# A change to a kernel

A Trainium2 kernel in Tile for eight cores. Each change is traced through the code before it is run; then its result is given, and at the end why.

## The inputs

From the reference program:

~~~python
kernel_name = 'mk_cond_resid_d2_seqx_r4_274de9'
~~~

The reference program's inputs, by name, type and shape, before any split over the cores:

~~~text
x: bfloat16 [4, 512, 512]
cond_2048: bfloat16 [4, 512]
L0_cond_rms_weight: bfloat16 [512]
L0_cond_Wk: bfloat16 [512, 512]
L0_cond_Wo: bfloat16 [512, 512]
L0_cond_ln_gamma: bfloat16 [512]
L0_cond_ln_beta: bfloat16 [512]
L1_cond_ada_w: bfloat16 [512, 3072]
L1_cond_ada_b: bfloat16 [3072]
L1_cond_qkv_w: bfloat16 [512, 6144]
L1_cond_qkv_b: bfloat16 [6144]
L1_cond_out_w: bfloat16 [2048, 512]
L1_cond_out_b: bfloat16 [512]
L1_cond_ffn_w1: bfloat16 [512, 2048]
L1_cond_ffn_b1: bfloat16 [2048]
L1_cond_ffn_w2: bfloat16 [2048, 512]
L1_cond_ffn_b2: bfloat16 [512]
~~~

## The kernel

This version passes the check below.

~~~python
import contextlib
import concourse.bass as bass
import concourse.tile as tile
from concourse import mybir
from concourse.masks import make_identity
from concourse.libnrt import PhysicalAddress, get_dma_mask_from_physical, logical_to_physical_core_id
BF = mybir.dt.bfloat16
F32 = mybir.dt.float32
I32 = mybir.dt.int32
ALU = mybir.AluOpType
ACTF = mybir.ActivationFunctionType
AX = mybir.AxisListType
ET = mybir.EngineType
GROUPS = [list(range(8))]
def input_shard_spec():
    return {"x": (("core_a", "core_b"), None, None)}
def kernel(tc, ins, outs):
    nc = tc.nc
    ins = {k: v[tuple(slice(None) for _ in v.shape)] for k, v in ins.items()}
    x_in = ins["x"]
    cond = ins["cond_2048"]
    out = outs[0]
    xflat = x_in.flatten_outer_dims()
    with (
        tc.sbuf_pool(name="const", bufs=1) as cp,
        tc.sbuf_pool(name="work", bufs=1) as wp,
        tc.psum_pool(name="ps", bufs=1) as pp,
        contextlib.ExitStack() as front,
    ):
        ap = front.enter_context(tc.sbuf_pool(name="ada", bufs=1))
        early = contextlib.ExitStack()
        fp = early.enter_context(tc.sbuf_pool(name="front", bufs=1))
        def psum(tag, shape, dt=F32, bufs=2):
            return pp.tile(shape, dt, name=tag, tag=tag, bufs=bufs)
        coll = contextlib.ExitStack()
        x1T = cp.tile([128, 2, 4, 256], BF, name="x1T")
        send = cp.tile([128, 8, 256], BF, name="send")
        otown = cp.tile([128, 8, 256], BF, name="otown")
        otpeer = cp.tile([128, 8, 256], BF, name="otpeer")
        ev0 = cp.tile([128, 8, 512], BF, name="ev0")
        ev1 = cp.tile([128, 2, 8, 256], BF, name="ev1")
        def swap(dst, src, sem):
            for arm in tc.SwitchCoreId([ET.Pool], n=128):
                me = arm.pa.phys
                pa = PhysicalAddress.from_phys(me ^ 1)
                cc.remote_dma(dst, src, remote_sem=cc.sems[sem], pid=pa.pnc, routing_id=pa.rid,
                              dma_engine_mask=get_dma_mask_from_physical(me, pa.phys))
            cc.wait_inc(cc.sems[sem], 16, acquire=[dst])
        cc = coll.enter_context(tc.collective(replica_groups=GROUPS, shared_outs=[x1T[:], otpeer[:], ev0[:], ev1[:]], sems=8))
        man = contextlib.ExitStack()
        man.enter_context(tc.manual_schedule(engines={ET.PE, ET.DVE, ET.Activation, ET.Pool, ET.SP}))
        ident = cp.tile([128, 128], BF, name="ident")
        ones_f = cp.tile([128, 128], F32, name="ones_f")
        ones_b = cp.tile([1, 128], BF, name="ones_b")
        epsc = cp.tile([128, 1], F32, name="epsc")
        warm = fp.tile([128, 512], BF, name="warm")
        ind = cp.tile([128, 4, 8], BF, name="ind")
        nc.vector.memset(warm[:], 0.0)
        nc.vector.memset(ind[:], 0.0)
        for j in range(4):
            nc.vector.memset(ind[0:64, j, 2 * j : 2 * j + 1], 1.0)
            nc.vector.memset(ind[64:128, j, 2 * j + 1 : 2 * j + 2], 1.0)
        nc.vector.memset(epsc[:], 1e-6)
        nc.vector.memset(ones_f[:], 1.0)
        nc.vector.memset(ones_b[:], 1.0)
        wk_sb = fp.tile([128, 4, 512], BF, name="wk_sb")
        x_all = fp.tile([128, 4, 512], BF, name="x_all")
        wo_sb = fp.tile([128, 4, 512], BF, name="wo_sb")
        x_sb = fp.tile([128, 2, 512], BF, name="x_sb")
        gb = fp.tile([128, 2, 512], BF, name="gb")
        rowsa = cp.tile([36, 128], BF, name="rowsa")
        rowsb = cp.tile([40, 128], BF, name="rowsb")
        biasbc = cp.tile([128, 2, 512], BF, name="biasbc")
        adabrow = cp.tile([1, 2, 512], BF, name="adabrow")
        ada_sb = ap.tile([128, 4, 3072], BF, name="ada_sb")
        qw_sb = cp.tile([128, 4, 3, 1024], BF, name="qw_sb")
        ow_sb = cp.tile([128, 16, 512], BF, name="ow_sb")
        w1_sb = cp.tile([128, 4, 2048], BF, name="w1_sb")
        adav = ins["L1_cond_ada_w"].rearrange("(k p) c -> p k c", p=128)
        qwv = ins["L1_cond_qkv_w"].rearrange("(k p) (s c) -> p k s c", p=128, s=3)
        qkvb = ins["L1_cond_qkv_b"].rearrange("(s a p) -> a s p", s=3, p=128)
        ow = ins["L1_cond_out_w"]
        nc.scalar.dma_start(out=wk_sb[:], in_=ins["L0_cond_Wk"].rearrange("(j p) d -> p j d", p=128))
        nc.scalar.dma_start(out=rowsa[0:4, :], in_=ins["L0_cond_rms_weight"].rearrange("(a p) -> a p", p=128))
        nc.scalar.dma_start(out=rowsa[4:8, :], in_=cond[1, :].rearrange("(a p) -> a p", p=128))
        nc.scalar.dma_start(out=rowsa[12:36, :], in_=ins["L1_cond_ada_b"].rearrange("(a p) -> a p", p=128))
        nc.scalar.preload_act_table_set("natural_log_exp_and_others")
        pid = nc.partition_id(engines=[ET.SP, ET.Pool])
        hh = pid % 2
        bidx = pid // 2
        nc.sync.dma_start(out=x_all[:], in_=xflat.rearrange("(j p) d -> p j d", p=128))
        nc.sync.dma_start(out=rowsa[8:12, :], in_=cond[bass.ds(bidx, 1), :].rearrange("o (a p) -> (o a) p", p=128))
        nc.sync.dma_start(out=wo_sb[:], in_=ins["L0_cond_Wo"].rearrange("(j p) d -> p j d", p=128))
        nc.sync.dma_start(out=x_sb[:], in_=xflat[bass.ds(hh * 256, 256), :].rearrange("(j p) d -> p j d", p=128))
        for j, name in enumerate(("L0_cond_ln_gamma", "L0_cond_ln_beta")):
            nc.sync.dma_start(out=gb[:, j, :], in_=ins[name].unsqueeze(0).to_broadcast([128, 512]))
        nc.sync.dma_start(out=ada_sb[:, :, 0:1024], in_=adav[:, :, 0:1024])
        for s in (2, 0, 1):
            nc.sync.dma_start(out=qw_sb[:, :, s, 0:512], in_=qwv[:, :, s, bass.ds(hh * 1024, 512)])
        make_identity(nc, ident[:])
        for s in range(3):
            nc.gpsimd.dma_start(out=rowsb[8 * s : 8 * s + 8, :], in_=qkvb[bass.ds(hh * 8, 8), s, :])
        nc.gpsimd.dma_start(out=rowsb[24:40, :], in_=ins["L1_cond_ffn_b1"].rearrange("(a p) -> a p", p=128))
        def dummy(n, w=512):
            p = psum("o", [128, 512], bufs=1)
            for _ in range(n):
                nc.tensor.matmul(p[:, 0:w], lhsT=warm[:, 0:128], rhs=warm[:, 0:w], start=True, stop=True)
        wkT = fp.tile([128, 4, 512], BF, name="wkT")
        woT = fp.tile([128, 4, 512], BF, name="woT")
        cols = cp.tile([128, 36], F32, name="cols")
        condc = cp.tile([128, 4], BF, name="condc")
        condbc = cp.tile([128, 4, 128], BF, name="condbc")
        rwq = cp.tile([128, 4], F32, name="rwq")
        blkb = cp.tile([128, 4, 8], BF, name="blkb")
        kst = cp.tile([128, 4, 16], F32, name="kst")
        sm = cp.tile([128, 64], F32, name="sm")
        bw = fp.tile([8, 512], BF, name="bw")
        wl = cp.tile([8, 128], BF, name="wl")
        xb = fp.tile([128, 2, 512], F32, name="xb")
        def wtrans(w_src, w_dst, c):
            pt = psum("tp", [128, 512], BF)
            for j in range(4):
                nc.tensor.transpose(pt[:, j * 128 : (j + 1) * 128], w_src[:, j, c * 128 : (c + 1) * 128], ident[:])
            if c % 2 == 0:
                nc.vector.tensor_copy(w_dst[:, c, :], pt[:])
            else:
                nc.scalar.copy(w_dst[:, c, :], pt[:])
        ksum = fp.tile([128, 16], F32, name="ksum")
        rsx = cp.tile([128, 2], F32, name="rsx")
        bwm = cp.tile([8, 1], F32, name="bwm")
        wlf = fp.tile([8, 128], F32, name="wlf")
        dummy(8)
        for c in range(4):
            wtrans(wk_sb, wkT, c)
        pb = psum("mm", [128, 4, 8])
        for c in range(4):
            for j in range(4):
                nc.tensor.matmul(pb[:, c, :], lhsT=x_all[:, j, c * 128 : (c + 1) * 128], rhs=ind[:, j, :], start=(j == 0), stop=(j == 3))
        nc.vector.tensor_copy(blkb[:], pb[:])
        pc = psum("mm", [128, 36], BF)
        nc.tensor.transpose(pc[:], rowsa[:], ident[0:36, 0:36])
        nc.vector.tensor_copy(cols[:], pc[:])
        nc.vector.tensor_tensor(rwq[:], cols[:, 0:4], cols[:, 4:8], op=ALU.mult)
        dummy(1)
        pk = psum("mm", [128, 4, 8])
        for c in range(4):
            for k in range(4):
                nc.tensor.matmul(pk[:, c, :], lhsT=wkT[:, k, c * 128 : (c + 1) * 128], rhs=blkb[:, k, :], start=(k == 0), stop=(k == 3))
        nc.scalar.activation(kst[:, :, 0:8], pk[:], ACTF.Square)
        nc.vector.tensor_tensor(kst[:, :, 8:16], pk[:], rwq[:].unsqueeze(2).to_broadcast([128, 4, 8]), op=ALU.mult)
        nc.vector.tensor_reduce(ksum[:], kst[:].rearrange("p k n -> p n k"), axis=AX.X, op=ALU.add)
        nc.gpsimd.tensor_copy(condbc[:], cols[:, 8:12].unsqueeze(2).to_broadcast([128, 4, 128]))
        for j in range(2):
            nc.gpsimd.tensor_tensor(xb[:, j, :], x_sb[:, j, :], gb[:, 1, :], op=ALU.add)
        wtrans(wo_sb, woT, 0)
        wtrans(wo_sb, woT, 1)
        dummy(2)
        nc.vector.tensor_reduce(rsx[:, 0:1], x_sb[:, 0, :], axis=AX.X, op=ALU.add)
        ps_ = psum("mm", [128, 16])
        nc.tensor.matmul(ps_[:], lhsT=ones_f[:], rhs=ksum[:], start=True, stop=True)
        nc.scalar.activation(sm[:, 0:8], ps_[:, 0:8], ACTF.Ln, bias=epsc[:], scale=1.0 / 512)
        nc.scalar.activation(sm[:, 32:40], sm[:, 0:8], ACTF.Exp, scale=-0.5)
        wtrans(wo_sb, woT, 2)
        wtrans(wo_sb, woT, 3)
        nc.vector.tensor_tensor(sm[:, 8:16], sm[:, 32:40], ps_[:, 8:16], op=ALU.mult)
        nc.vector.tensor_reduce(sm[:, 16:17], sm[:, 8:16], axis=AX.X, op=ALU.max, negate=True)
        nc.scalar.activation(sm[:, 24:32], sm[:, 8:16], ACTF.Exp, bias=sm[:, 16:17], scale=1.0, accum_out=sm[:, 17:18])
        nc.vector.tensor_reduce(rsx[:, 1:2], x_sb[:, 1, :], axis=AX.X, op=ALU.add)
        nc.vector.tensor_copy(condc[:], cols[:, 8:12])
        nc.vector.reciprocal(sm[:, 18:19], sm[:, 17:18])
        nc.vector.tensor_tensor(sm[0:8, 48:56], sm[0:8, 24:32], ident[0:8, 0:8], op=ALU.mult)
        nc.vector.tensor_reduce(sm[0:8, 19:20], sm[0:8, 48:56], axis=AX.X, op=ALU.add)
        nc.vector.tensor_scalar(wl[:], sm[0:8, 19:20].to_broadcast([8, 128]), sm[0:8, 18:19], None, op0=ALU.mult)
        pbw = psum("mm", [8, 512])
        for k in range(4):
            nc.tensor.matmul(pbw[:], lhsT=blkb[:, k, :], rhs=woT[:, k, :], start=(k == 0), stop=(k == 3))
        nc.scalar.activation(bw[:], pbw[:], ACTF.Identity, accum_out=bwm[:])
        nc.vector.tensor_copy(wlf[:], wl[:])
        px = [psum("s", [128, 512], bufs=3) for j in range(2)]
        pxa = [psum("tp", [128, 512]) for j in range(2)]
        for p in pxa, px:
            for j in range(2):
                nc.tensor.matmul(p[j][:], lhsT=ident[:], rhs=x_sb[:, j, :], start=True, stop=False)
        pm = psum("mm", [128, 1])
        nc.tensor.matmul(pm[:], lhsT=wlf[:], rhs=bwm[:], start=True, stop=True)
        for j in range(2):
            for p in pxa, px:
                nc.tensor.matmul(p[j][:], lhsT=wl[:], rhs=bw[:], start=False, stop=True)
        adac = cp.tile([128, 24], F32, name="adac")
        def ada_cols(c0, n):
            pa = psum("o", [128, 8], bufs=1)
            for c in range(n):
                for k in range(4):
                    nc.tensor.matmul(pa[:, c : c + 1], lhsT=ada_sb[:, k, (c0 + c) * 128 : (c0 + c + 1) * 128], rhs=condc[:, k : k + 1], start=(k == 0), stop=(k == 3))
            nc.vector.tensor_tensor(adac[:, c0 : c0 + n], pa[:, 0:n], cols[:, 12 + c0 : 12 + c0 + n], op=ALU.add)
            nc.vector.tensor_scalar(adac[:, c0 + 4 : c0 + 8], adac[:, c0 + 4 : c0 + 8], 1.0, None, op0=ALU.add)
        x2 = cp.tile([128, 2, 512], F32, name="x2")
        def rstd(dst, tmp, var, scale=1.0):
            nc.scalar.activation(tmp, var, ACTF.Ln, bias=epsc[:], scale=scale)
            nc.scalar.activation(dst, tmp, ACTF.Exp, scale=-0.5)
        def bn(s, src):
            st = wp.tile([128, 6], F32, name="st", tag="st", bufs=4)
            nc.vector.bn_stats(st[:], src)
            nc.vector.bn_aggr(s[:, 0:2], st[:])
        def rsqrt(u, xv, w):
            ui, xi = u.bitcast(I32), xv.bitcast(I32)
            nc.vector.tensor_scalar(ui, xi, 1, None, op0=ALU.logical_shift_right)
            nc.vector.tensor_scalar(ui, ui, -1, 0x5F3759DF, op0=ALU.mult, op1=ALU.add)
            for c in (3.0, 12.0):
                nc.vector.scalar_tensor_tensor(w, u, xv, u, op0=ALU.mult, op1=ALU.mult)
                nc.vector.scalar_tensor_tensor(u, w, c, u, op0=ALU.subtract, op1=ALU.mult)
        def lnstat():
            return wp.tile([128, 8], F32, name="lnst", tag="lnst", bufs=4)
        def ln_norm(s, src):
            xn = wp.tile([128, 512], BF, name="xn", tag="xn", bufs=2)
            nc.vector.tensor_scalar(xn[:], src, s[:, 0:1], s[:, 3:4], op0=ALU.subtract, op1=ALU.mult)
            return xn
        def ln_T(xn, dst, t0, sh, sc):
            for half in range(2):
                pt = psum("tp", [128, 2, 128], BF)
                for c in (0, 1):
                    cc_ = 2 * half + c
                    nc.tensor.transpose(pt[:, c, :], xn[:, cc_ * 128 : (cc_ + 1) * 128], ident[:])
                for c in (0, 1):
                    cc_ = 2 * half + c
                    d = dst[:, cc_, t0 : t0 + 128]
                    if half == 0:
                        nc.vector.tensor_scalar(d, pt[:, c, :], adac[:, sc + cc_ : sc + cc_ + 1], adac[:, sh + cc_ : sh + cc_ + 1], op0=ALU.mult, op1=ALU.add)
                    else:
                        nc.scalar.activation(d, pt[:, c, :], ACTF.Identity, bias=adac[:, sh + cc_ : sh + cc_ + 1], scale=adac[:, sc + cc_ : sc + cc_ + 1])
        nm = cp.tile([128, 16], F32, name="nm")
        nc.vector.tensor_scalar(nm[:, 0:2], rsx[:], pm[:], -1.0 / 512, op0=ALU.add, op1=ALU.mult)
        tt = [wp.tile([128, 512], F32, name="t", tag="t", bufs=2) for j in range(2)]
        sq = fp.tile([128, 512], BF, name="sq")
        for j in range(2):
            nc.scalar.activation(sq[:], pxa[j][:], ACTF.Square, bias=nm[:, j : j + 1], scale=1.0, accum_out=nm[:, 2 + j : 3 + j])
            rstd(nm[:, 6 + j : 7 + j], nm[:, 4 + j : 5 + j], nm[:, 2 + j : 3 + j], 1.0 / 512)
        for j in range(2):
            nc.vector.scalar_tensor_tensor(tt[j][:], px[j][:], nm[:, j : j + 1], gb[:, 0, :], op0=ALU.add, op1=ALU.mult)
        l1 = [lnstat(), lnstat()]
        nc.vector.scalar_tensor_tensor(x2[:, 0, :], tt[0][:], nm[:, 6:7], xb[:, 0, :], op0=ALU.mult, op1=ALU.add, accum_out=nm[:, 8:9])
        nc.vector.scalar_tensor_tensor(x2[:, 1, :], tt[1][:], nm[:, 7:8], xb[:, 1, :], op0=ALU.mult, op1=ALU.add)
        nc.vector.tensor_scalar(l1[0][:, 4:5], nm[:, 8:9], -1.0 / 512, None, op0=ALU.mult)
        nc.vector.tensor_scalar(l1[0][:, 0:1], nm[:, 8:9], 1.0 / 512, None, op0=ALU.mult)
        bn(l1[1], x2[:, 1, :])
        nc.scalar.activation(sq[:], x2[:, 0, :], ACTF.Square, bias=l1[0][:, 4:5], scale=1.0, accum_out=l1[0][:, 5:6])
        rstd(l1[0][:, 3:4], l1[0][:, 2:3], l1[0][:, 5:6], 1.0 / 512)
        rstd(l1[1][:, 3:4], l1[1][:, 2:3], l1[1][:, 1:2])
        ada_cols(0, 8)
        dummy(9)
        xn = [ln_norm(l1[j], x2[:, j, :]) for j in range(2)]
        ln_T(xn[0], x1T[:, 0], 0, 0, 4)
        dummy(2)
        ln_T(xn[1], x1T[:, 0], 128, 0, 4)
        dummy(3)
        pcb = psum("mm", [128, 40], BF)
        nc.tensor.transpose(pcb[:], rowsb[:], ident[0:40, 0:40])
        colsb = cp.tile([128, 40], F32, name="colsb")
        nc.vector.tensor_copy(colsb[:], pcb[:])
        swap(x1T[:, 1], x1T[:, 0], 0)
        for j, name in enumerate(("L1_cond_out_b", "L1_cond_ffn_b2")):
            nc.gpsimd.dma_start(out=biasbc[:, j, :], in_=ins[name].unsqueeze(0).to_broadcast([128, 512]))
        for gi, c0 in ((0, 1024), (1, 2560)):
            nc.gpsimd.dma_start(out=adabrow[:, gi, :], in_=ins["L1_cond_ada_b"][c0 : c0 + 512].unsqueeze(0))
        for s in (2, 0, 1):
            nc.gpsimd.dma_start(out=qw_sb[:, :, s, 512:1024], in_=qwv[:, :, s, bass.ds(hh * 1024 + 512, 512)])
        nc.gpsimd.dma_start(out=ada_sb[:, :, 1024:3072], in_=adav[:, :, 1024:3072])
        nc.gpsimd.dma_start(out=ow_sb[:, 0:8, :], in_=ow[bass.ds(hh * 1024, 1024), :].rearrange("(a p) d -> p a d", p=128))
        nc.gpsimd.dma_start(out=ow_sb[:, 8:16, :], in_=ow[bass.ds((1 - hh) * 1024, 1024), :].rearrange("(a p) d -> p a d", p=128))
        nc.gpsimd.dma_start(out=w1_sb[:], in_=ins["L1_cond_ffn_w1"].rearrange("(k p) c -> p k c", p=128))
        early.close()
        lp = front.enter_context(tc.sbuf_pool(name="late", bufs=1, reuse_waits="tile"))
        w2_sb = lp.tile([128, 16, 512], BF, name="w2_sb")
        nc.gpsimd.dma_start(out=w2_sb[:], in_=ins["L1_cond_ffn_w2"].rearrange("(k p) c -> p k c", p=128))
        man.close()
        gates = cp.tile([128, 2, 512], F32, name="gates")
        def gate_rows(gi):
            c0 = (1024, 2560)[gi]
            pg = psum("s", [128, 512], bufs=3)
            for k in range(4):
                nc.tensor.matmul(pg[:], lhsT=condbc[:, k, :], rhs=ada_sb[:, k, c0 : c0 + 512], start=(k == 0), stop=False)
            nc.tensor.matmul(pg[:], lhsT=ones_b[:], rhs=adabrow[:, gi, :], start=False, stop=True)
            nc.scalar.copy(gates[:, gi, :], pg[:])
        SCALE = 128.0 ** -0.5
        v_sb = cp.tile([128, 2, 4, 512], BF, name="v_sb")
        qT, kT = {}, {}
        def qk_evac(h, s, p):
            t = wp.tile([128, 512], BF, name=f"qk{s}", tag=f"qk{s}", bufs=3)
            b = colsb[:, 8 * s + h : 8 * s + h + 1]
            if s == 0:
                nc.vector.tensor_scalar(t[:], p[:], b, SCALE, op0=ALU.add, op1=ALU.mult)
                qT[h] = t
            else:
                nc.scalar.activation(t[:], p[:], ACTF.Identity, bias=b, scale=1.0)
                kT[h] = t
        def qk(h, s):
            p = psum("mm", [128, 512])
            for k in range(4):
                nc.tensor.matmul(p[:], lhsT=qw_sb[:, k, s, h * 128 : (h + 1) * 128], rhs=x1T[:, :, k, :], start=(k == 0), stop=(k == 3))
            qk_evac(h, s, p)
        def qk_half(h, s, half, p):
            for k in range(4):
                nc.tensor.matmul(p[:, half * 256 : half * 256 + 256], lhsT=qw_sb[:, k, s, h * 128 : (h + 1) * 128], rhs=x1T[:, half, k, :], start=(k == 0), stop=(k == 3))
        def vproj(g, j):
            p = psum("mm", [128, 512])
            for k in range(4):
                lhsT = x1T[:, j // 2, k, (j % 2) * 128 : (j % 2 + 1) * 128]
                nc.tensor.matmul(p[:], lhsT=lhsT, rhs=qw_sb[:, k, 2, g * 512 : (g + 1) * 512], start=(k == 0), stop=(k == 3))
            nc.scalar.copy(v_sb[:, g, j, :], p[:])
        P, ST = {}, {}
        def score(h, i):
            if i == 0:
                ST[h] = wp.tile([128, 12], F32, name="sst", tag="sst", bufs=3)
            s = ST[h]
            p = psum("s", [128, 512], bufs=3)
            nc.tensor.matmul(p[:], lhsT=qT[h][:, i * 128 : (i + 1) * 128], rhs=kT[h][:], start=True, stop=True)
            nc.vector.tensor_reduce(s[:, i : i + 1], p[:], axis=AX.X, op=ALU.max, negate=True)
            pr = wp.tile([128, 512], BF, name="pr", tag="pr", bufs=4)
            nc.scalar.activation(pr[:], p[:], ACTF.Exp, bias=s[:, i : i + 1], scale=1.0, accum_out=s[:, 4 + i : 5 + i])
            nc.vector.reciprocal(s[:, 8 + i : 9 + i], s[:, 4 + i : 5 + i])
            pn = wp.tile([128, 512], BF, name="pn", tag="pn", bufs=8)
            nc.vector.tensor_scalar(pn[:], pr[:], s[:, 8 + i : 9 + i], None, op0=ALU.mult)
            P[h, i] = pn
        PT = {}
        def ptrans(h, j):
            pt = psum("tp", [128, 512], BF)
            for i in range(4):
                nc.tensor.transpose(pt[:, i * 128 : (i + 1) * 128], P[h, i][:, j * 128 : (j + 1) * 128], ident[:])
            ptb = wp.tile([128, 512], BF, name="ptb", tag="ptb", bufs=4)
            if j % 2 == 0:
                nc.vector.tensor_copy(ptb[:], pt[:])
            else:
                nc.scalar.copy(ptb[:], pt[:])
            PT[h, j] = ptb
        PO = {}
        def pv(h, j):
            if j == 0:
                PO[h] = psum("o", [128, 512], bufs=1)
            po = PO[h]
            nc.tensor.matmul(po[:], lhsT=v_sb[:, h // 4, j, (h % 4) * 128 : (h % 4 + 1) * 128], rhs=PT[h, j][:], start=(j == 0), stop=(j == 3))
            if j == 3:
                b = colsb[:, 16 + h : 17 + h]
                nc.vector.tensor_scalar(send[:, h, :], po[:, 256:512], b, None, op0=ALU.add)
                nc.scalar.activation(otown[:, h, :], po[:, 0:256], ACTF.Identity, bias=b, scale=1.0)
        acc = {}
        def oproj(i, heads):
            if i not in acc:
                acc[i] = psum("mm", [128, 512])
            for a in heads:
                s_ = otown if a < 8 else otpeer
                nc.tensor.matmul(acc[i][:], lhsT=s_[:, a % 8, i * 128 : (i + 1) * 128], rhs=ow_sb[:, a, :], start=(a == 0), stop=(a == 15))
        vproj(0, 0)
        vproj(0, 1)
        pq = [psum("mm", [128, 512]) for s in range(2)]
        for half in range(2):
            for s in range(2):
                qk_half(0, s, half, pq[s])
                if half == 1:
                    qk_evac(0, s, pq[s])
        vproj(0, 2)
        score(0, 0)
        score(0, 1)
        vproj(0, 3)
        score(0, 2)
        score(0, 3)
        qk(1, 0)
        qk(1, 1)
        extra = {
            (0, 2): lambda: vproj(1, 0),
            (0, 3): lambda: vproj(1, 1),
            (1, 2): lambda: vproj(1, 2),
            (1, 3): lambda: vproj(1, 3),
            (1, 1): lambda: gate_rows(0),
                        (6, 1): lambda: oproj(0, range(0, 6)),
            (7, 0): lambda: (oproj(0, range(8, 14)), oproj(0, (6,))),
            (7, 2): lambda: oproj(1, range(0, 4)),
            (7, 3): lambda: oproj(1, range(8, 14)),
        }
        x2g = cp.tile([128, 2, 512], F32, name="x2g")
        x2hl = cp.tile([128, 2, 512], BF, name="x2hl")
        def fold_bias(gi, dst):
            gbias = wp.tile([128, 512], F32, name="gbias", tag="gbias", bufs=1)
            nc.gpsimd.tensor_tensor(gbias[:], biasbc[:, gi, :], gates[:, gi, :], op=ALU.mult)
            for i in range(2):
                nc.gpsimd.tensor_tensor(dst[:, i, :], x2[:, i, :], gbias[:], op=ALU.add)
        def fold_gate(heads):
            for a in heads:
                nc.gpsimd.tensor_tensor(ow_sb[:, a, :], ow_sb[:, a, :], gates[:, 0, :], op=ALU.mult)
        for h in range(8):
            if 2 <= h < 6:
                fold_gate(range((h - 2) * 4, (h - 2) * 4 + 4))
            if h == 6:
                fold_bias(0, x2g)
                nc.gpsimd.tensor_copy(x2hl[:, 0, :], x2g[:, 0, :])
                nc.gpsimd.tensor_tensor(x2hl[:, 1, :], x2g[:, 0, :], x2hl[:, 0, :], op=ALU.subtract)
            for i in range(4):
                if h + 1 < 8:
                    score(h + 1, i)
                ptrans(h, i)
                if h + 2 < 8 and i < 2:
                    qk(h + 2, i)
                if (h, i) in extra:
                    extra[h, i]()
                if i >= 1:
                    pv(h, i - 1)
            pv(h, 3)
            if h % 2 == 1:
                swap(otpeer[:, h - 1 : h + 1, :], send[:, h - 1 : h + 1, :], 1 + h // 2)
        for e in range(2):
            nc.tensor.matmul(acc[0][:], lhsT=ident[:], rhs=x2hl[:, e, :], start=False, stop=False)
        oproj(0, (7, 14, 15))
        x3 = lp.tile([128, 2, 512], F32, name="x3")
        x2T = lp.tile([128, 2, 4, 128], BF, name="x2T")
        man.enter_context(tc.manual_schedule(engines={ET.PE, ET.DVE, ET.Activation}))
        ls = [lnstat(), lnstat()]
        bn(ls[0], acc[0][:])
        rstd(ls[0][:, 3:4], ls[0][:, 2:3], ls[0][:, 1:2])
        nc.scalar.preload_act_table(ACTF.Gelu)
        ada_cols(12, 8)
        gate_rows(1)
        xn = ln_norm(ls[0], acc[0][:])
        ln_T(xn, x2T[:, 0], 0, 12, 16)
        nc.scalar.copy(x3[:, 0, :], acc[0][:])
        oproj(1, (4, 5, 6, 7, 14, 15))
        nc.vector.tensor_tensor(x3[:, 1, :], acc[1][:], x2g[:, 1, :], op=ALU.add)
        bn(ls[1], x3[:, 1, :])
        nc.vector.tensor_scalar(ls[1][:, 2:3], ls[1][:, 1:2], 256.0, 256e-6, op0=ALU.mult, op1=ALU.add)
        rsqrt(ls[1][:, 3:4], ls[1][:, 2:3], ls[1][:, 4:5])
        xn1 = ln_norm(ls[1], x3[:, 1, :])
        fold_bias(1, x2)
        for i in range(2):
            nc.gpsimd.tensor_tensor(x3[:, i, :], x3[:, i, :], x2[:, i, :], op=ALU.add)
        hT = lp.tile([128, 2, 16, 128], BF, name="hT")
        fin = lp.tile([128, 2, 512], BF, name="fin")
        ov = out[:, :, :].flatten_outer_dims().rearrange("(r i p) d -> i p r d", r=8, i=2, p=128)
        def gather(i, c0, w, slots, sem):
            for arm in tc.SwitchCoreId([ET.Pool], n=256):
                base = arm.logical - arm.logical % 8
                phys = [logical_to_physical_core_id(base + r, arm.node_id_4, trn_type="TRN2") for r in range(8)]
                me = arm.logical % 8
                if me == 0:
                    total = sum(bin(get_dma_mask_from_physical(phys[r], phys[0])).count("1") for r in range(1, 8))
                    cc.wait_inc(cc.sems[sem], total, acquire=[slots])
                else:
                    pa = PhysicalAddress.from_phys(phys[0], node_id=arm.node_id_4)
                    cc.remote_dma(slots[:, me, :], fin[:, i, c0 : c0 + w], remote_sem=cc.sems[sem], pid=pa.pnc, routing_id=pa.rid,
                                  dma_engine_mask=get_dma_mask_from_physical(phys[me], phys[0]))
            nc.scalar.dma_start(out=ov[i, :, 0, c0 : c0 + w], in_=fin[:, i, c0 : c0 + w])
            with tc.If(pid == 0):
                nc.sync.dma_start(out=ov[i, :, 1:8, c0 : c0 + w], in_=slots[:, 1:8, :])
        for i in range(2):
            for m in range(16):
                p = psum(("s", "s", "s", "tp", "tp")[m % 5], [128, 128], bufs=3 if m % 5 < 3 else 2)
                for k in range(4):
                    nc.tensor.matmul(p[:], lhsT=w1_sb[:, k, m * 128 : (m + 1) * 128], rhs=x2T[:, i, k, :], start=(k == 0), stop=(k == 3))
                nc.scalar.activation(hT[:, i, m, :], p[:], ACTF.Gelu, bias=colsb[:, 24 + m : 25 + m], scale=1.0)
                if i == 0 and m == 13:
                    ln_T(xn1, x2T[:, 1], 0, 12, 16)
            for c0, w, slots, sem in ((0, 512, ev0[:], 5),) if i == 0 else ((0, 256, ev1[:, 0], 6), (256, 256, ev1[:, 1], 7)):
                p = psum("mm", [128, w])
                for m in range(16):
                    nc.tensor.matmul(p[:], lhsT=hT[:, i, m, :], rhs=w2_sb[:, m, c0 : c0 + w], start=(m == 0), stop=(m == 15))
                t = wp.tile([128, w], F32, name="t", tag="t", bufs=2)
                nc.vector.tensor_tensor(t[:], p[:], gates[:, 1, c0 : c0 + w], op=ALU.mult)
                nc.vector.tensor_tensor(fin[:, i, c0 : c0 + w], t[:], x3[:, i, c0 : c0 + w], op=ALU.add)
                gather(i, c0, w, slots, sem)
        man.close()
        coll.close()
~~~

## The check

Each version is built for the chip and then run in the instruction-level simulator with its race detector on. The run must end, and the outputs must be finite and agree with the reference within bounds. A version can fail by a data race, a semaphore race, a deadlock, NaN or inf, wrong values, a read of memory that it has not written, or a refusal by the build. The simulator fills memory that was never written with NaN and refuses most reads of bytes that still belong to an earlier tile. Tile gives a tile its slot at its first write; tiles of one tag take their slots in the order in which the code first writes them, while other ready work may be reordered; a deadlock over slots is found when the kernel is built.

## Change 1, to the kernel above

~~~diff
--- before.py
+++ after.py
@@ -187,8 +187,8 @@
             for p in pxa, px:
                 nc.tensor.matmul(p[j][:], lhsT=wl[:], rhs=bw[:], start=False, stop=True)
         adac = cp.tile([128, 24], F32, name="adac")
-        def ada_cols(c0, n):
-            pa = psum("o", [128, 8], bufs=1)
+        def ada_cols(c0, n, tag="mm", bufs=2):
+            pa = psum(tag, [128, 8], bufs=bufs)
             for c in range(n):
                 for k in range(4):
                     nc.tensor.matmul(pa[:, c : c + 1], lhsT=ada_sb[:, k, (c0 + c) * 128 : (c0 + c + 1) * 128], rhs=condc[:, k : k + 1], start=(k == 0), stop=(k == 3))
@@ -276,7 +276,7 @@
         gates = cp.tile([128, 2, 512], F32, name="gates")
         def gate_rows(gi):
             c0 = (1024, 2560)[gi]
-            pg = psum("s", [128, 512], bufs=3)
+            pg = psum("mm", [128, 512])
             for k in range(4):
                 nc.tensor.matmul(pg[:], lhsT=condbc[:, k, :], rhs=ada_sb[:, k, c0 : c0 + 512], start=(k == 0), stop=False)
             nc.tensor.matmul(pg[:], lhsT=ones_b[:], rhs=adabrow[:, gi, :], start=False, stop=True)
@@ -370,11 +370,11 @@
             (0, 3): lambda: vproj(1, 1),
             (1, 2): lambda: vproj(1, 2),
             (1, 3): lambda: vproj(1, 3),
-            (1, 1): lambda: gate_rows(0),
+            (1, 0): lambda: gate_rows(0),
+            (2, 2): lambda: gate_rows(1),
                         (6, 1): lambda: oproj(0, range(0, 6)),
             (7, 0): lambda: (oproj(0, range(8, 14)), oproj(0, (6,))),
             (7, 2): lambda: oproj(1, range(0, 4)),
-            (7, 3): lambda: oproj(1, range(8, 14)),
         }
         x2g = cp.tile([128, 2, 512], F32, name="x2g")
         x2hl = cp.tile([128, 2, 512], BF, name="x2hl")
@@ -383,16 +383,17 @@
             nc.gpsimd.tensor_tensor(gbias[:], biasbc[:, gi, :], gates[:, gi, :], op=ALU.mult)
             for i in range(2):
                 nc.gpsimd.tensor_tensor(dst[:, i, :], x2[:, i, :], gbias[:], op=ALU.add)
-        def fold_gate(heads):
-            for a in heads:
-                nc.gpsimd.tensor_tensor(ow_sb[:, a, :], ow_sb[:, a, :], gates[:, 0, :], op=ALU.mult)
+        def fold_gate(w, gi, rows):
+            for a in rows:
+                nc.gpsimd.tensor_tensor(w[:, a, :], w[:, a, :], gates[:, gi, :], op=ALU.mult)
         for h in range(8):
-            if 2 <= h < 6:
-                fold_gate(range((h - 2) * 4, (h - 2) * 4 + 4))
-            if h == 6:
+            if h == 2:
                 fold_bias(0, x2g)
                 nc.gpsimd.tensor_copy(x2hl[:, 0, :], x2g[:, 0, :])
                 nc.gpsimd.tensor_tensor(x2hl[:, 1, :], x2g[:, 0, :], x2hl[:, 0, :], op=ALU.subtract)
+            if h == 4:
+                fold_bias(1, x2)
+                fold_gate(w2_sb, 1, range(16))
             for i in range(4):
                 if h + 1 < 8:
                     score(h + 1, i)
@@ -401,6 +402,8 @@
                     qk(h + 2, i)
                 if (h, i) in extra:
                     extra[h, i]()
+                if (h, i) == (1, 1):
+                    fold_gate(ow_sb, 0, range(16))
                 if i >= 1:
                     pv(h, i - 1)
             pv(h, 3)
@@ -408,28 +411,27 @@
                 swap(otpeer[:, h - 1 : h + 1, :], send[:, h - 1 : h + 1, :], 1 + h // 2)
         for e in range(2):
             nc.tensor.matmul(acc[0][:], lhsT=ident[:], rhs=x2hl[:, e, :], start=False, stop=False)
+        man.enter_context(tc.manual_schedule(engines={ET.PE, ET.DVE, ET.Activation}))
+        dummy(4)
         oproj(0, (7, 14, 15))
         x3 = lp.tile([128, 2, 512], F32, name="x3")
         x2T = lp.tile([128, 2, 4, 128], BF, name="x2T")
-        man.enter_context(tc.manual_schedule(engines={ET.PE, ET.DVE, ET.Activation}))
         ls = [lnstat(), lnstat()]
         bn(ls[0], acc[0][:])
         rstd(ls[0][:, 3:4], ls[0][:, 2:3], ls[0][:, 1:2])
         nc.scalar.preload_act_table(ACTF.Gelu)
-        ada_cols(12, 8)
-        gate_rows(1)
+        ada_cols(12, 8, "o", 1)
+        oproj(1, range(4, 10))
         xn = ln_norm(ls[0], acc[0][:])
         ln_T(xn, x2T[:, 0], 0, 12, 16)
-        nc.scalar.copy(x3[:, 0, :], acc[0][:])
-        oproj(1, (4, 5, 6, 7, 14, 15))
+        oproj(1, range(10, 16))
         nc.vector.tensor_tensor(x3[:, 1, :], acc[1][:], x2g[:, 1, :], op=ALU.add)
         bn(ls[1], x3[:, 1, :])
         nc.vector.tensor_scalar(ls[1][:, 2:3], ls[1][:, 1:2], 256.0, 256e-6, op0=ALU.mult, op1=ALU.add)
         rsqrt(ls[1][:, 3:4], ls[1][:, 2:3], ls[1][:, 4:5])
         xn1 = ln_norm(ls[1], x3[:, 1, :])
-        fold_bias(1, x2)
-        for i in range(2):
-            nc.gpsimd.tensor_tensor(x3[:, i, :], x3[:, i, :], x2[:, i, :], op=ALU.add)
+        nc.vector.tensor_tensor(x3[:, 0, :], acc[0][:], x2[:, 0, :], op=ALU.add)
+        nc.gpsimd.tensor_tensor(x3[:, 1, :], x3[:, 1, :], x2[:, 1, :], op=ALU.add)
         hT = lp.tile([128, 2, 16, 128], BF, name="hT")
         fin = lp.tile([128, 2, 512], BF, name="fin")
         ov = out[:, :, :].flatten_outer_dims().rearrange("(r i p) d -> i p r d", r=8, i=2, p=128)
@@ -445,7 +447,7 @@
                     pa = PhysicalAddress.from_phys(phys[0], node_id=arm.node_id_4)
                     cc.remote_dma(slots[:, me, :], fin[:, i, c0 : c0 + w], remote_sem=cc.sems[sem], pid=pa.pnc, routing_id=pa.rid,
                                   dma_engine_mask=get_dma_mask_from_physical(phys[me], phys[0]))
-            nc.scalar.dma_start(out=ov[i, :, 0, c0 : c0 + w], in_=fin[:, i, c0 : c0 + w])
+            nc.sync.dma_start(out=ov[i, :, 0, c0 : c0 + w], in_=fin[:, i, c0 : c0 + w])
             with tc.If(pid == 0):
                 nc.sync.dma_start(out=ov[i, :, 1:8, c0 : c0 + w], in_=slots[:, 1:8, :])
         for i in range(2):
@@ -454,15 +456,13 @@
                 for k in range(4):
                     nc.tensor.matmul(p[:], lhsT=w1_sb[:, k, m * 128 : (m + 1) * 128], rhs=x2T[:, i, k, :], start=(k == 0), stop=(k == 3))
                 nc.scalar.activation(hT[:, i, m, :], p[:], ACTF.Gelu, bias=colsb[:, 24 + m : 25 + m], scale=1.0)
-                if i == 0 and m == 13:
-                    ln_T(xn1, x2T[:, 1], 0, 12, 16)
             for c0, w, slots, sem in ((0, 512, ev0[:], 5),) if i == 0 else ((0, 256, ev1[:, 0], 6), (256, 256, ev1[:, 1], 7)):
                 p = psum("mm", [128, w])
                 for m in range(16):
                     nc.tensor.matmul(p[:], lhsT=hT[:, i, m, :], rhs=w2_sb[:, m, c0 : c0 + w], start=(m == 0), stop=(m == 15))
-                t = wp.tile([128, w], F32, name="t", tag="t", bufs=2)
-                nc.vector.tensor_tensor(t[:], p[:], gates[:, 1, c0 : c0 + w], op=ALU.mult)
-                nc.vector.tensor_tensor(fin[:, i, c0 : c0 + w], t[:], x3[:, i, c0 : c0 + w], op=ALU.add)
+                    if i == 0 and m == 5:
+                        ln_T(xn1, x2T[:, 1], 0, 12, 16)
+                nc.vector.tensor_tensor(fin[:, i, c0 : c0 + w], p[:], x3[:, i, c0 : c0 + w], op=ALU.add)
                 gather(i, c0, w, slots, sem)
         man.close()
         coll.close()
~~~

### Trace

1. The hunks in order.
 - `ada_cols` gains a tag and `bufs`, with default "mm" and 2.
 - `gate_rows` moves from tag "s" to "mm".
 - `extra`: `gate_rows(0)` goes to (1,0), `gate_rows(1)` to (2,2), and the `oproj(1, range(8, 14))` entry goes.
 - `fold_gate` takes a weight tile, a gate index and rows. `ow_sb` is folded at (1,1) and `w2_sb` at h == 4. `fold_bias(0, x2g)` moves to h == 2 and `fold_bias(1, x2)` to h == 4.
 - The manual region opens earlier and starts with `dummy(4)` (PSUM "o", SBUF `warm`). `ada_cols(12, 8, "o", 1)`; `oproj(1, ...)` is split into 4..9 and 10..15; `x3` is built differently.
 - The output DMA of row block 0 moves from the scalar queue to the sync queue.
 - `ln_T(xn1, ...)` moves into the second FFN product of i = 0 at m == 5. The `t` multiply goes.

2. "mm" slots in the front part. First writes run pb, pc, pk, ps_, pbw, pm, pa, pcb, on alternating slots 0,1,0,1,0,1,0,1. Does `pa` of `ada_cols(0, 8)` meet a live tile? It takes the slot of `pbw`, last read by `nc.scalar.activation(bw[:], pbw[:], ...)`, which comes earlier. `pcb` takes the slot of `pm`, last read by the `nm[:, 0:2]` instruction, also earlier. The eight column groups in `pa` run one after another, so a `start` that clears the bank's bits finds only finished columns. The bank total stays at mm 2 + o 1 + s 3 + tp 2 = 8.

3. "mm" slots in the attention loop. `qk(h + 2, i)` is issued up to h = 5, i = 1. `gate_rows` at (1,0) and (2,2) and `vproj` at (1,2) and (1,3) each evacuate their tile at once. `acc[0]` begins at (6,1) and `acc[1]` at (7,2), and nothing else takes "mm" until the FFN product. That product's p takes a slot that `acc[0]` or `acc[1]` has freed; the later of their last readers is `nc.vector.tensor_tensor(x3[:, 0, :], acc[0][:], x2[:, 0, :], ...)`. That line precedes it and needs nothing from p, so no cycle over these slots.

4. Accumulation of the output projection. `acc[0]` gets 0..5, then 8..13, then 6, then the two identity products, then 7, 14, 15. `acc[1]` gets 0..3, 4..9, 10..15. Each head from 0 to 15 occurs once, `start` falls on a = 0 and `stop` on a = 15. Heads 8 to 13 need the swaps at h = 1, 3 and 5, while 14 and 15 need the swap at h = 7; all are earlier in the code. Complete.

5. Folding order. `gates[:, 0]` is written at (1,0), and `fold_gate(ow_sb, 0, range(16))` follows at (1,1). The first reader of `ow_sb` is (6,1). `gates[:, 1]` is written at (2,2) and first read at h == 4. `fold_bias(0, x2g)` reads `x2` at h == 2, before `fold_bias(1, x2)` overwrites it at h == 4. All operands of these GpSimd operations are in SBUF, so the rule that GpSimd cannot touch PSUM is kept.

6. Arithmetic. Before: fin = p·gate1 + x3, with x3 = acc + x2 + b2·gate1 (plus `x2g` for row block 1). Now `w2_sb` carries gate1 by output column, so p already includes it. x3[0] = acc[0] + x2 with x2 already holding b2·gate1. x3[1] is normalised before the GpSimd addition, as before. The main numeric difference is one extra bf16 rounding of `w2_sb`. Values hold.

7. The new vector operations. `fin = p + x3` and `x3[:, 0] = acc[0] + x2` each take one PSUM input, within the limit of one that the Trainium skill states for VectorE. `fin` is in SBUF, so its bf16 dtype is legal.

8. `ln_T` inside the FFN product. After m == 5 the transposes write tag "tp", a different bank from p, so p's bits are not cleared. The "tp" tiles of the first FFN product are released by Gelu activations queued earlier. `x2T[:, 1]` is read only at i = 1. Nothing fails here.

9. The output DMA. It writes `ov[i, :, 0, ...]`, disjoint from the `1:8` rows inside the `tc.If`. It depends on `fin`, written by the vector engine. The remote slots are acquired as before. No new overlap.

10. `dummy(4)`. Its body reads `warm[:, 0:128]` and `warm[:, 0:w]`. Who owns those bytes at this point? `warm = fp.tile([128, 512], BF, name="warm")` belongs to the pool "front", entered on `early`. Every earlier `dummy` call precedes `early.close()`. The new call stands after it, and after `lp = front.enter_context(tc.sbuf_pool(name="late", bufs=1, reuse_waits="tile"))`. The space of "front" has been handed on.

11. Does "late" really cover `warm`? `warm` is the first tile of "front" to be written and takes 1 KiB per partition. `w2_sb` is the first tile of "late" and takes 16 × 512 × 2 = 16 KiB per partition. With the later pool laid over the closed one, `w2_sb` includes the bytes of `warm`. The exact placement is not printed, but the pool stack points to it.

12. What must happen for `w2_sb` to get its bytes? A tile's release depends on all its accessors, and the reuse waits are per tile. `warm` now has a last accessor in `dummy(4)`. So `nc.gpsimd.dma_start(out=w2_sb[:], ...)` needs `dummy(4)` to have finished.

13. Can `dummy(4)` finish first? The `w2_sb` load is inside the first manual region, whose engines include Pool, and it is the last Pool instruction there. Later Pool work (`fold_bias(0, x2g)`, `x2hl`, `fold_gate(ow_sb, ...)`, the `otpeer` swaps) stands behind it in the code. On the tensor engine, `dummy(4)` opens the second manual region; `oproj(0, range(0, 6))` and `nc.tensor.matmul(acc[0][:], lhsT=ident[:], rhs=x2hl[:, e, :], ...)` stand before it in the code. Those need `ow_sb` folded and `x2hl`, both Pool results that the code makes after the load. If the queues keep the order of the code, the cycle is: `w2_sb` load → release of `warm` → `dummy(4)` → `x2hl` products → Pool work → `w2_sb` load.

14. Could it show itself otherwise? If closing the pool released `warm` without regard to later accessors, the matmuls would read bytes holding `w2_sb`, a read of another tile's data. Their result is never read, so wrong values could not follow. How the builder treats a tile accessed after its pool closed is not printed. The rule that a release waits for every accessor favours the cycle.

15. Weighing. Slots, folds, accumulation and output writes all close. The single fault is `dummy(4)` reading `warm` after `early.close()`. It does not depend on timing. The likeliest first sign is a slot deadlock found at build, with a refused read of reused bytes as the nearest alternative.

Verdict before the run: it deadlocks (chance of passing: 6 in 100).

### Result

The version passed the check.

## Why change 1 passed

A near version read memory that it had not written, or went out of bounds:

~~~text
concourse.bass_interp.WorkerFailure: Worker process crashed during simulation: 1 (exit code 1), 2 (exit code 1), 3 (exit code 1), 4 (exit code 1), 5 (exit code 1), 6 (exit code 1), 7 (exit code 1), 8 (exit code 1)
Worker 1 raised RuntimeError: Attempt to read data for sbuf tensor gates_594 (id: 60) accessed memory that's uninitialized
(The other workers' errors are in this exception's `raised`, and on stderr.)
~~~

From that version to this one:

~~~diff
--- before.py
+++ after.py
@@ -388,6 +388,4 @@
                 nc.gpsimd.tensor_tensor(w[:, a, :], w[:, a, :], gates[:, gi, :], op=ALU.mult)
         for h in range(8):
-            if h == 1:
-                fold_gate(ow_sb, 0, range(16))
             if h == 2:
                 fold_bias(0, x2g)
@@ -405,4 +403,6 @@
                 if (h, i) in extra:
                     extra[h, i]()
+                if (h, i) == (1, 1):
+                    fold_gate(ow_sb, 0, range(16))
                 if i >= 1:
                     pv(h, i - 1)
~~~

The most breakable place is the new early `ow_sb` fold. Tile derives dependencies from accesses in the order the code makes them, so a read placed before every write of its tile has no producer to wait for.

In the near version `fold_gate(ow_sb, 0, range(16))` stood at `if h == 1:`, ahead of the inner loop. `gates[:, 0, :]` is filled only by `(1, 0): lambda: gate_rows(0)`, called inside that loop. Hence "sbuf tensor gates_594 (id: 60) accessed memory that's uninitialized".

Here `if (h, i) == (1, 1):` puts the fold one trip after `gate_rows(0)`, and before the first reader of `ow_sb` at (6,1). The second gate keeps the same order: `gate_rows(1)` at (2,2), then `fold_bias(1, x2)` and `fold_gate(w2_sb, 1, range(16))` at `h == 4`. The deciding rule, no read before the write, comes from the check and the message.

The run also shows that `dummy(4)` after `early.close()` made no cycle and drew no refusal. Its PSUM result is never read. How a closed pool's tile is treated is not printed.

On a chip. No chip run of this version is shown, and a pass in the simulator leaves that open.

The trace in hindsight. Step 13 went wrong, while step 12 can stand: "`warm` now has a last accessor in `dummy(4)`. So `nc.gpsimd.dma_start(out=w2_sb[:], ...)` needs `dummy(4)` to have finished." It was assumed that Pool work traced after the `w2_sb` load stays behind that load. The code closes the first manual region right after that load, and the second region does not list Pool, which should have cast doubt on such an order.

Step 11 also took the overlap of `w2_sb` and `warm` from pool order, with no placement printed. Step 14 admitted that the builder's treatment was unknown, yet step 15 called the fault independent of timing and the forecast rested on it.

Step 5 did reach the real risk and closed it with the right order, as did steps 3, 4 and 6 for slots, accumulation and arithmetic. Step 14's last sentence, that the release rule "favours the cycle", leaned on the same assumption. The alternative that step 15 named, a refused read of reused bytes, did not occur either.

To carry over. When a fold of a gate into weights is moved earlier, check that the call producing the gate comes before the fold in the order the code runs, including work called from a table inside the loop. For a tile used after its pool closes, do not conclude that there is a cycle unless that later use depends on the load; a manual region's order holds only inside the region.
